# A change to a kernel

A Trainium2 kernel in raw Bass. Each change is traced through the code before it is run; then its result is given, and at the end why.

## The inputs

From the reference program:

~~~python
kernel_name = 'mk_metaformer_d2_conv_nhwc384_r4_db607d'
~~~

The reference program's inputs, by name, type and shape:

~~~text
x: float32 [16, 16, 16, 96]
L0_conv_qkv_w: float32 [288, 96]
L0_conv_qkv_b: float32 [288]
L0_conv_proj_w: float32 [96, 96]
L0_conv_proj_b: float32 [96]
L0_conv_logit_scale: float32 [12, 1, 1]
L0_conv_cpb_w1: float32 [128, 2]
L0_conv_cpb_b1: float32 [128]
L0_conv_cpb_w2: float32 [12, 128]
L0_ffn_W1: float32 [384, 96]
L0_ffn_b1: float32 [384]
L0_ffn_W2: float32 [96, 384]
L0_ffn_b2: float32 [96]
L1_conv_w_q: float32 [96, 96]
L1_conv_b_q: float32 [96]
L1_conv_w_off0: float32 [3, 3, 16, 96]
L1_conv_b_off0: float32 [96]
L1_conv_ln_g: float32 [96]
L1_conv_ln_b: float32 [96]
L1_conv_w_offp: float32 [16, 2]
L1_conv_w_k: float32 [96, 96]
L1_conv_b_k: float32 [96]
L1_conv_w_v: float32 [96, 96]
L1_conv_b_v: float32 [96]
L1_conv_w_o: float32 [96, 96]
L1_conv_b_o: float32 [96]
L1_ffn_gate_w: float32 [96, 4]
L1_ffn_gate_b: float32 [4]
L1_ffn_w1: float32 [4, 96, 384]
L1_ffn_b1: float32 [4, 384]
L1_ffn_w2: float32 [4, 384, 96]
L1_ffn_b2: float32 [4, 96]
~~~

## The kernel

This version passes the check below. Parts that the changes do not touch are left out, as marked.

~~~python
from contextlib import ExitStack
import concourse.bass as bass
from concourse import mybir
F32 = mybir.dt.float32
BF16 = mybir.dt.bfloat16
ALU = mybir.AluOpType
ACT = mybir.ActivationFunctionType
AX = mybir.AxisListType
RMAX = bass.bass_isa.ReduceOp.max
P = 128
IMAGES = 16
SIDE = 16
TOK = SIDE * SIDE
TILES = TOK // P
C = 96
HEADS = 12
HD = C // HEADS
PAIRS = HEADS // 2
SLOT = 64
SPLIT = 6 * HD
MASKROWS = 5
MAXCOL = SPLIT + MASKROWS
# ... lines 23 to 28 left out
QIMG = GROUPS * GIMG
EPSQ = 1e-5
QB = 128.0
LIM = QB - EPSQ
DG = 6
GC = C // DG
EXPERTS = 4
REL = 15 * 15
SHIFT = 4
# ... lines 38 to 45 stand in the diff
        def sb(name, shape, dt=F32):
            return ctx.enter_context(nc.sbuf_tensor(name, shape, dt))
        ident = sb("ident", [P, P])
        identb = sb("identb", [P, P], BF16)
        perm_in = sb("perm_in", [P, P])
        perm_out = sb("perm_out", [P, P])
        flip = sb("flip", [WIN, P])
        mask_q = sb("mask_q", [P, TILES, MASKROWS])
        mask_k = sb("mask_k", [P, TILES, MASKROWS])
# ... lines 55 to 113 left out
        norms = {h: dict(stats=sb(h + "stats", [P, TILES, 6]), mv=sb(h + "mv", [P, TILES, 2]),
                         veps=sb(h + "veps", [P, TILES]), rstd=sb(h + "rstd", [P, TILES])) for h in "ps"}
        f_xn = sb("f_xn", [P, TILES, C])
        b_xn = sb("b_xn", [P, TILES, C])
        f_xnt = sb("f_xnt", [C + 1, TOK])
        b_xnt = sb("b_xnt", [C + 1, TOK])
        xst = sb("xst", [C + 1, TOK])
        sq = sb("sq", [P, TILES, 2, HEADS, HD])
        ss = sb("ss", [P, TILES, 2 * HEADS])
        rn = sb("rn", [P, TILES, 2, HEADS])
        qk = sb("qk", [P, 2, TILES, HEADS, HD])
# ... lines 125 to 130 stand in the diff
        nm = sb("nm", [P, TILES, 2, PAIRS])
        nmr = sb("nmr", [P, TILES, 2, PAIRS])
        prob = sb("prob", [P, 4, 2, TOK])
        ot = sb("ot", [P, 3, TOK])
        rec = sb("rec", [P, TILES, HEADS])
        on = sb("on", [P, TILES, C])
        ont = sb("ont", [C + 1, TOK])
        hb = sb("hb", [P, 3, MT, TOK])
        ycl = sb("ycl", [C, TOK])
        qpad = sb("qpad", [C, 3, SIDE + 2, SIDE])
        tn = sb("tn", [P, TILES, C])
        tnt = sb("tnt", [C, TOK])
        th = sb("th", [C, 2, TOK])
        hat = sb("hat", [C, 2, TOK])
        hatx = sb("hatx", [P, TILES, DG, SIDE])
# ... lines 146 to 154 left out
        ps = ctx.enter_context(nc.psum_tensor("ps", [P, 8, 512], F32))
# ... lines 156 to 162 left out
        xn_dram = nc.dram_tensor("xn_scratch", [TOK, C], F32).ap()
        bt_dram = nc.dram_tensor("bt_scratch", [HEADS, REL], F32).ap()
# ... lines 165 to 171 left out
        def signals(prefix, owner, **counts):
            for k, n in counts.items():
                made[prefix + k] = (Signal(prefix + k, n), owner)
# ... lines 175 to 178 left out
        bias_dma = plain_sem("bias_dma")
        setup_dve = plain_sem("setup_dve")
        setup_pool = plain_sem("setup_pool")
        setup_pe = plain_sem("setup_pe")
        setup_act = plain_sem("setup_act")
        gam = [plain_sem(f"gamma{n}") for n in range(2)]
        gam_all = [plain_sem(f"gamma_all{n}") for n in range(2)]
        gam_ready = [plain_sem(f"gamma_ready{n}") for n in range(2)]
        own_sems = {k: plain_sem(k) for k in ("dve_first", "dve_mid", "dve_last", "dve_sample", "pool_split")}
# ... lines 188 to 194 stand in the diff
        signals("b_", "dve", cl=3, gm=3)
        signals("b_", "act", h=3, y2_sb=3)
        signals("b_", "pe", y2=3)
# ... lines 198 to 205 stand in the diff
        def S(name):
            return made[name][0].sem
        def waits(eng, prefix, i):
            def w(name, k):
                sig = made[prefix + name][0]
                eng.wait_ge(sig.sem, sig.at(i, k))
            return w
        def prime(eng, who):
# ... lines 214 to 216 left out
        settled = {k: plain_sem("settled_" + k) for k in ("sp", "pool", "pe")}
        def settle(eng, who):
            eng.sem_inc(settled[who], 1)
# ... lines 220 to 225 left out
        def run_pass(eng, order, **parts):
            depth = len(parts)
            for j in range(1, depth):
                turn_of(order, {c: p(j - n) for n, (c, p) in enumerate(parts.items()) if j > n})
            with eng.Fori(depth, IMAGES + 1) as j:
                turn_of(order, {c: p(j - n) for n, (c, p) in enumerate(parts.items())})
            for j in range(IMAGES + 1, IMAGES + depth):
                turn_of(order, {c: p(j - n) for n, (c, p) in enumerate(parts.items()) if j - n <= IMAGES})
# ... lines 234 to 236 left out
        class Own:
            def __init__(self, eng, sem):
                self.eng, self.sem, self.n = eng, own_sems[sem], 0
                eng.sem_clear(self.sem)
            def mark(self, ins):
                ins.then_inc(self.sem, 1)
                self.n += 1
                return self.n
            def wait(self, n):
                self.eng.wait_ge(self.sem, n)
            def link(self, ins):
                self.wait(self.mark(ins))
# ... lines 249 to 252 left out
        def _(sp):
            prime(sp, "sp")
            for t, name in loads:
                sp.dma_start(t[:], A[name]).then_inc(weights_in, 16)
            sp.wait_ge(setup_act, 2)
            sp.dma_start(bt_dram, bt_sb[:, :]).then_inc(bt_dma, 16)
            sp.wait_ge(bt_dma, 16)
            for rj in range(8):
                for cj in range(8):
                    src = bt_dram.rearrange("h (r c) -> h r c", c=15)[:, rj:rj + 8, cj:cj + 8]
                    sp.dma_start(ebraw[rj * 8 + cj:rj * 8 + cj + 1, :, :], src).then_inc(bt_dma, 16)
            sp.wait_ge(setup_dve, DSETUP)
            for k in range(3):
                for t in range(TILES):
                    sp.dma_start(bias3[k:k + 1, :, t, :], bpart[:, k, 0:EXPERTS * C].rearrange("p (h n) -> p h n", h=2)).then_inc(bias_dma, 16)
                sp.dma_start(cbias3[k:k + 1, :], bpart[:, k, EXPERTS * C:]).then_inc(bias_dma, 16)
# ... lines 269 to 271 left out
                return ((bass.ds(base + SHIFT * SIDE, P), 0, slice(0, P)),
                        (bass.ds(base + SHIFT * SIDE + P, cut), 1, slice(0, cut)),
                        (bass.ds(base, P - cut), 1, slice(cut, P)))
            def project_a(i):
                w = waits(sp, "a_", i)
                w("xn", 0)
                settle(sp, "sp")
                for rows_, t, part in shifted(i):
# ... lines 280 to 285 stand in the diff
            def finish_a(i):
                w = waits(sp, "a_", i)
                yield
                yield
                w("x1", 1)
                settle(sp, "sp")
                for rows_, t, part in shifted(i):
# ... lines 293 to 299 stand in the diff
                w = waits(sp, "c_", i)
                base = (i - 1) * TOK
                w("xadd", 0)
                settle(sp, "sp")
                sp.dma_start(xraw[:, :, :], x1_dram[bass.ds(base, TOK), :].rearrange("(t p) c -> p t c", p=P)).then_inc(S("c_x_in"), 16)
                yield
                yield
                w("rows_in", 0)
                settle(sp, "sp")
                w("xn", 1)
                settle(sp, "sp")
                sp.dma_start(xn_dram.rearrange("(t p) c -> p t c", p=P), f_xn[:, :, :]).then_inc(S("c_xn_out"), 16)
                for _ in range(ORDER_C.count("o") - 3):
                    yield
                w("t3", 0)
                settle(sp, "sp")
                w("xn_out", 16)
                settle(sp, "sp")
                for g in range(DG):
                    src = xn_dram.rearrange("(r c) (g k) -> r c g k", c=SIDE, g=DG)[:, :, g, :]
                    sp.dma_start(rows[GC * g:GC * g + SIDE, g, :, :], src).then_inc(S("c_rows_in"), 16)
                yield
            def sample_c(i):
                for _ in range(ORDER_C.count("s")):
                    yield
            def attend_c(i):
                for _ in range(ORDER_C.count("a")):
                    yield
            def experts_c(i):
                w = waits(sp, "c_", i)
                base = (i - 1) * TOK
                for _ in range(ORDER_C.count("e") - 1):
                    yield
                w("acc", 2)
                settle(sp, "sp")
                sp.dma_start(out[bass.ds(base, TOK), :].rearrange("(t p) c -> p t c", p=P), acc[:, :, :]).then_inc(S("c_out"), 16)
                yield
            run_pass(sp, ORDER_C, o=offsets_c, s=sample_c, a=attend_c, e=experts_c)
            sp.wait_ge(S("c_out"), (IMAGES + 1) * 16)
        @block.gpsimd
        def _(pool):
# ... lines 341 to 346 left out
            setup(g.memset(stack[:], 0.0))
            setup(g.memset(va[:], 0.0))
            setup(g.memset(rows[:], 0.0))
            setup(g.memset(qpad[:], 0.0))
# ... lines 351 to 353 left out
            pool.wait_ge(setup_pool, 8)
            for t in range(TILES):
                for a, m in ((0, mask_q), (1, mask_k)):
                    setup(g.tensor_copy(stack[:, a, t, :, SPLIT:MAXCOL],
                                        m[:, t:t + 1, :].to_broadcast([P, HEADS, MASKROWS])))
            setup(g.memset(stack[:, 1, :, :, MAXCOL:FULL].rearrange("p t h c -> p (t h) c"), 1.0))
            setup(g.memset(va[:, :, :, HD:HD + 1], 1.0))
            pool.wait_ge(setup_pool, 14)
# ... lines 362 to 404 stand in the diff
                w = waits(pool, "a_", i)
                for _ in range(2):
                    yield
                w("var2", 1)
# ... lines 409 to 415 stand in the diff
            g.partition_all_reduce(ggall[:, 1], gg[:, 1], P, RMAX).then_inc(gam_all[1], 1)
            g.memset(stack[:, :, :, :, SPLIT:MAXCOL], 0.0).then_inc(setup_pool, 1)
            pool.wait_ge(setup_pool, 15)
            def offsets_c(i):
                w = waits(pool, "c_", i)
                yield
                w("var", 1)
                power("p", "c_rstd")
                for _ in range(4):
                    yield
                w("cvar", 1)
                power("p", "c_crstd")
                for _ in range(5):
                    yield
# ... lines 430 to 445 stand in the diff
                w = waits(pool, "c_", i)
                yield
                w("var3", 1)
                power("s", "c_rstd3")
                for _ in range(12):
                    yield
            run_pass(pool, ORDER_C, o=offsets_c, s=sample_c, a=attend_c, e=experts_c)
        @block.vector
        def _(dve):
# ... lines 455 to 467 left out
            setup(v.memset(ont[C:C + 1, :], 1.0))
# ... lines 469 to 480 left out
            for g in range(GROUPS):
                v.tensor_scalar(w1s[:, g1 * g:g1 * (g + 1)], w1[:, g1 * g:g1 * (g + 1)], wmean[0:C, 0, g:g + 1], None, ALU.subtract).then_inc(setup_dve, 1)
                v.tensor_scalar(w2s[:, :, gw * g:gw * (g + 1)], w2[:, :, gw * g:gw * (g + 1)], wmean[:, 1, g:g + 1], None, ALU.subtract).then_inc(setup_dve, 1)
            n[0] += 2 * GROUPS
            setup(v.tensor_copy(bpart[:, 0, :], be2[:]))
            setup(v.tensor_tensor(bres[:], be2[:], bpart[:, 0, :], ALU.subtract))
            setup(v.tensor_copy(bpart[:, 1, :], bres[:]))
            setup(v.tensor_tensor(bpart[:, 2, :], bres[:], bpart[:, 1, :], ALU.subtract))
# ... lines 489 to 493 left out
            def norm(half, own, srcs, eps, ready):
                n = norms[half]
                for t in range(TILES):
                    own.mark(v.bn_stats(n["stats"][:, t, :], srcs[t]))
                own.wait(own.n)
                for t in range(TILES):
                    own.mark(v.bn_aggr(n["mv"][:, t, :], n["stats"][:, t, :]))
                own.wait(own.n)
                v.tensor_scalar(n["veps"][:], n["mv"][:, :, 1], eps, None, ALU.add).then_inc(S(ready), 1)
            def normed(half, dst, srcs):
                n = norms[half]
                for t in range(TILES):
                    ins = v.tensor_scalar(dst[:, t, :], srcs[t], n["mv"][:, t, 0:1], n["rstd"][:, t:t + 1], ALU.subtract, ALU.mult)
# ... lines 507 to 509 left out
            def negmax_parts(own, ts):
                part = lambda k: stack[:, 0, ts, :, MAXCOL + k].rearrange("p t (b a) -> p t a b", a=2)
                own.link(v.tensor_copy(part(0), nm[:, ts]))
                own.link(v.tensor_tensor(nmr[:, ts], nm[:, ts], part(0), ALU.subtract))
                own.link(v.tensor_copy(part(1), nmr[:, ts]))
                return v.tensor_tensor(part(2), nmr[:, ts], part(1), ALU.subtract)
            def divide(own, t, bank):
                o = ps[:, bank, 0:384].rearrange("p (h c) -> p h c", c=32)
                own.link(v.reciprocal(rec[:, t, :], o[:, :, HD]))
                return v.tensor_tensor(on[:, t].rearrange("p (h c) -> p h c", c=HD), o[:, :, 0:HD],
                                       rec[:, t, :].to_broadcast([P, HEADS, HD]), ALU.mult)
            dve.wait_ge(setup_act, ASETUP)
            def project_a(i):
                w = waits(dve, "a_", i)
                own = Own(dve, "dve_first")
                w("x_in", 48)
                v.tensor_copy(kept(i), xin[:])
                norm("p", own, both(xin), 1e-6, "a_var")
                yield
                w("rstd", 1)
                normed("p", f_xn, both(xin)).then_inc(S("a_xn"), 1)
                yield
                w("sq", 2)
# ... lines 533 to 546 stand in the diff
                w = waits(dve, "a_", i)
                own = Own(dve, "dve_mid")
                yield
                for t in range(TILES):
                    w("s", t + 1)
                    own.link(v.tensor_reduce(nm[:, t], ps[:, 2 + 2 * t:4 + 2 * t, 0:PAIRS * WIN].rearrange("p a (b n) -> p a b n", n=WIN),
                                             AX.X, ALU.max, negate=True))
                    negmax_parts(own, slice(t, t + 1)).then_inc(S("a_nm"), 1)
                yield
                yield
                for t in range(TILES):
                    w("exp", t + 1)
# ... lines 559 to 562 left out
            def finish_a(i):
                w = waits(dve, "a_", i)
                own = Own(dve, "dve_last")
# ... lines 566 to 571 left out
                w("proj", 1)
                v.tensor_tensor(xres[:], kept(i), tiles(7, C), ALU.add).then_inc(S("a_x1"), 1)
                w("x1", 1)
                norm("s", own, both(xres), 1e-5, "a_var2")
                yield
                w("rstd2", 1)
                normed("s", b_xn, both(xres)).then_inc(S("a_xn2"), 1)
                yield
                w("y1_sb", 1)
# ... lines 581 to 587 stand in the diff
                dve.wait_ge(gam_all[n], 1)
                own.link(v.tensor_scalar(gs[:, n], ggall[:, n], EPSQ, None, ALU.add))
                own.link(v.reciprocal(gs[:, n], gs[:, n]))
                own.link(v.tensor_scalar(gs[:, n], gs[:, n], QB, None, ALU.mult))
                own.link(v.memset(qs[:], 0.0))
                v.tensor_copy(qs[:, 0:QIMG].rearrange("p (g n) -> p g n", n=GIMG),
                              gs[:, n].to_broadcast([P, GROUPS, GIMG])).then_inc(gam_ready[n], 1)
                dve.wait_ge(gam_ready[n], 1)
            dve.wait_ge(S("a_gm"), IMAGES + 1)
            gammas(0, gm1, qs1)
            with dve.Fori(1, GROUPS + 1) as i:
                own = Own(dve, "dve_first")
                w = waits(dve, "b_", i)
                for u in range(GIMG):
# ... lines 602 to 605 left out
                    own.link(v.tensor_scalar(h0, y1all[:, img].rearrange("p a m n -> p (a m n)"), qs1[:, img], LIM, ALU.mult, ALU.min))
# ... lines 607 to 614 left out
            def offsets_c(i):
                w = waits(dve, "c_", i)
                own = Own(dve, "dve_first")
                own.link(v.tensor_scalar(ycl[:], y2all[:, bass.ds(i - 1, 1), :].rearrange("p a n -> p (a n)"),
# ... lines 619 to 628 left out
                w("rstd", 1)
# ... lines 630 to 637 left out
                w("crstd", 1)
                own.link(normed("p", tn, both(tiles(0, C))))
                row = lambda x: x[:, :].rearrange("p (a c) -> p a c", a=1).to_broadcast([P, TILES, C])
                own.link(v.tensor_tensor(tn[:], tn[:], row(lng), ALU.mult))
# ... lines 642 to 646 left out
                w("tanh", 1)
                flat = lambda x: x[:].rearrange("p a n -> p (a n)")
                own.link(v.scalar_tensor_tensor(flat(th), flat(th), SIDE / 2.0, flat(posc), ALU.mult, ALU.add))
                own.link(v.scalar_tensor_tensor(flat(hat), flat(th), -1.0, flat(th), ALU.mult, ALU.min))
                v.tensor_scalar(flat(hat), flat(hat), 1.0, 0.0, ALU.add, ALU.max).then_inc(S("c_hat"), 1)
                yield
            def sample_c(i):
                w = waits(dve, "c_", i)
                own = Own(dve, "dve_sample")
                for k in range(6):
                    t, b = k // 3, k % 3
                    if k == 0:
                        w("hatx", 1)
                    w("t3", k + 1)
                    hx = hatx[:, t, 2 * b:2 * b + 2, :].rearrange("p g c -> p (g c)")
# ... lines 662 to 668 left out
                    else:
                        own.link(ins)
# ... lines 671 to 674 left out
            def attend_c(i):
                w = waits(dve, "c_", i)
                own = Own(dve, "dve_mid")
# ... lines 678 to 696 left out
            def experts_c(i):
                w = waits(dve, "c_", i)
                own = Own(dve, "dve_last")
# ... lines 700 to 706 left out
                w("rstd3", 1)
                normed("s", b_xn, both(xres)).then_inc(S("c_xn3"), 1)
                yield
                w("gate", 1)
                own.link(v.tensor_copy(sc[:], tiles(7, EXPERTS)))
                own.link(v.tensor_reduce(scm[:], sc[:], AX.X, ALU.max))
                v.tensor_tensor(sc[:], sc[:], scm[:].to_broadcast([P, TILES, EXPERTS]), ALU.subtract).then_inc(S("c_gsub"), 1)
                yield
                w("gexp", 1)
# ... lines 716 to 721 stand in the diff
                    own.mark(v.tensor_tensor(gt[:, t], other, mine, ALU.is_gt))
                    own.mark(v.tensor_tensor(eq[:, t], other, mine, ALU.is_equal))
                own.wait(own.n)
                for t in range(TILES):
# ... lines 726 to 740 stand in the diff
                    w("y", half + 1)
                    for e in range(2):
                        src = acc if half or e else xres
                        for t in range(TILES):
                            ins = v.scalar_tensor_tensor(acc[:, t, :], tiles(7, 2 * C)[:, t, C * e:C * e + C],
                                                         sc[:, t, 2 * half + e:2 * half + e + 1], src[:, t, :], ALU.mult, ALU.add)
                            if e == 0:
                                own.mark(ins)
                        if e == 0:
                            own.wait(own.n)
                    ins.then_inc(S("c_acc"), 1)
                    if half == 0:
                        w("acc", 1)
                        for _ in range(4):
                            yield
                yield
            run_pass(dve, ORDER_C, o=offsets_c, s=sample_c, a=attend_c, e=experts_c)
        @block.scalar
        def _(act):
# ... lines 760 to 768 left out
            act.wait_ge(setup_pe, 4)
            setup(a.copy(bt_sb[:], ps[0:HEADS, 2, 0:REL]))
            act.wait_ge(setup_pe, 5)
            setup(a.activation(ebz[:, 0:6], ps[:, 3, 0:384].rearrange("p (h n) -> p h n", n=WIN), ACT.Tanh, scale=0.5))
            setup(a.activation(ebz[:, 6:12], ps[:, 4, 0:384].rearrange("p (h n) -> p h n", n=WIN), ACT.Tanh, scale=0.5))
            act.wait_ge(setup_dve, DSETUP)
            setup(a.activation(expbias[:], ebz[:].rearrange("p (b a) n -> p a b n", a=2), ACT.Exp))
            setup(a.activation(lscale[:], lscale[:], ACT.Exp))
# ... lines 777 to 784 stand in the diff
                    ins = a.copy(d[:, :, HD * (b + 2):HD * (b + 2) + HD], s_)
                ins.then_inc(ready, 1)
            def turned(w, sig, k, x, t, bank):
                w(sig, k)
                return a.copy(stackt[:, x, :, P * t:P * t + P], bank_bf(bank))
            def project_a(i):
                w = waits(act, "a_", i)
                yield
# ... lines 793 to 808 stand in the diff
                for t in range(TILES):
                    turned(w, "qt", t + 1, 0, t, 2 + 2 * t).then_inc(S("a_qt_sb"), 1)
                    turned(w, "kt", t + 1, 1, t, 3 + 2 * t).then_inc(S("a_kt_sb"), 1)
                yield
                yield
                for t in range(TILES):
                    turned(w, "q2t", t + 1, 0, t, 2 + 2 * t).then_inc(S("a_q2t_sb"), 1)
                yield
                for t in range(TILES):
                    w("st", t + 1)
# ... lines 819 to 823 left out
                for k in range(2):
                    ins = a.copy(ot[:].rearrange("p s (t w n) -> p t s w n", t=TILES, w=2)[:, :, :, k, :],
# ... lines 826 to 828 left out
            def finish_a(i):
                w = waits(act, "a_", i)
                yield
                w("ontp", 1)
                a.copy(ont[0:C, :], ps[0:C, 6, 0:TOK]).then_inc(S("a_ont"), 1)
                yield
                yield
                w("x2t", 1)
                a.copy(b_xnt[0:C, :], ps[0:C, 6, 0:TOK]).then_inc(S("a_x2t_sb"), 1)
                yield
                w("y1", 1)
                for m in range(MT):
                    ins = a.activation(y1all[:, bass.ds(i - 1, 1), m, :].rearrange("p a n -> p (a n)"),
# ... lines 842 to 848 stand in the diff
                for u in range(GIMG):
                    h0 = hb[:, u].rearrange("p m n -> p (m n)")
                    w("cl", u + 1)
                    a.activation(h0, h0, ACT.Gelu).then_inc(S("b_h"), 1)
                for u in range(GIMG):
                    img = bass.ds((i - 1) * GIMG + u, 1)
                    w("y2", u + 1)
                    a.activation(y2all[:, img, k:TOK].rearrange("p a n -> p (a n)"), ps[0:C, u, 0:TOK - k], ACT.Identity, bias=b2[:, 0:1])
                    a.activation(y2all[:, img, 0:k].rearrange("p a n -> p (a n)"), ps[0:C, u, TOK - k:TOK], ACT.Identity,
                                 bias=b2[:, 0:1]).then_inc(S("b_y2_sb"), 1)
            def offsets_c(i):
                w = waits(act, "c_", i)
# ... lines 861 to 863 left out
                a.copy(f_xnt[0:C, :], ps[0:C, 0, 0:TOK]).then_inc(S("c_xnt"), 1)
# ... lines 865 to 868 left out
                a.copy(qpad[:, 0, 1:1 + SIDE, 1:SIDE], qc[:, :, 0:SIDE - 1])
                a.copy(qpad[:, 1, 1:1 + SIDE, :], qc)
                a.copy(qpad[:, 2, 1:1 + SIDE, 0:SIDE - 1], qc[:, :, 1:SIDE]).then_inc(S("c_qpad"), 1)
                w("q_sb", 0)
                a.copy(q_new[:, :], ps[:, 0, TOK:TOK + TILES * C]).then_inc(S("c_q_new"), 1)
# ... lines 874 to 880 left out
                a.copy(tnt[:, :], ps[0:C, 0, 0:TOK]).then_inc(S("c_tnt"), 1)
# ... lines 882 to 884 left out
                yield
                w("mul", 0)
                w("hxt", 1)
                a.copy(hatx[:].rearrange("p t g c -> p (t g c)"), ps[:, 0, 0:2 * C]).then_inc(S("c_hatx"), 1)
                yield
            def sample_c(i):
                w = waits(act, "c_", i)
                w("split", 0)
# ... lines 893 to 900 stand in the diff
                w("kv", 1)
                w("va", 0)
                kv = tiles(1, 2 * C)
# ... lines 904 to 912 stand in the diff
                for t in range(TILES):
                    turned(w, "qt", t + 1, 0, t, 2 + 2 * t).then_inc(S("c_qt_sb"), 1)
                    turned(w, "kt", t + 1, 1, t, 3 + 2 * t).then_inc(S("c_kt_sb"), 1)
                yield
                for u in range(6):
                    yield
                for t in range(TILES):
                    turned(w, "q2t", t + 1, 0, t, 2 + t).then_inc(S("c_q2t_sb"), 1)
                yield
                for u in range(12):
                    w("st", u + 1)
                    if u >= 4:
                        w("pv", u - 3)
                    a.activation(prob[:, u % 4].rearrange("p b n -> p (b n)"), ps[:, 4 + u % 2, :], ACT.Exp,
                                 scale=float(HD) ** -0.5).then_inc(S("c_exp"), 1)
                    if u % 2:
                        yield
                for s in range(3):
                    w("pv", (8, 8, 12)[s])
                    a.copy(ot[:, s, :], ps[:, 2 + s // 2, TOK * (s % 2):TOK * (s % 2) + TOK]).then_inc(S("c_ot"), 1)
                yield
                yield
            def experts_c(i):
                w = waits(act, "c_", i)
                w("ontp", 1)
                a.copy(ont[0:C, :], ps[0:C, 6, 0:TOK]).then_inc(S("c_ont"), 1)
# ... lines 939 to 942 left out
                a.copy(b_xnt[0:C, :], ps[0:C, 6, 0:TOK]).then_inc(S("c_x3t_sb"), 1)
# ... lines 944 to 954 left out
            run_pass(act, ORDER_C, o=offsets_c, s=sample_c, a=attend_c, e=experts_c)
        @block.tensor
        def _(pe):
# ... lines 958 to 961 left out
            def turn(bank, x, t):
                for b in range(PAIRS):
                    ins = m.transpose(bank_bf(bank)[:, b, :], stack[:, x, t].rearrange("p h c -> p (h c)")[:, P * b:P * b + P], identb[:])
# ... lines 965 to 978 left out
                ins = mm(ps[:, 3 + b, 0:384], flip[:], ebraw[:, 6 * b:6 * b + 6, :].rearrange("p h n -> p (h n)"))
            ins.then_inc(setup_pe, 1)
            pe.wait_ge(setup_act, ASETUP)
            pe.wait_ge(setup_dve, DSETUP)
            pe.wait_ge(setup_pool, 14)
            pe.wait_ge(bias_dma, 144)
            def window(t, k):
                return slice(P * t + WIN * k, P * t + WIN * k + WIN)
# ... lines 987 to 994 stand in the diff
                ins.then_inc(S("a_xt"), 1)
                yield
                w("xnt", 1)
# ... lines 998 to 1003 stand in the diff
                w("split", 1)
                w("copies", 1)
                w("ot", 0)
                for t in range(TILES):
                    turn(2 + 2 * t, 0, t).then_inc(S("a_qt"), 1)
                    turn(3 + 2 * t, 1, t).then_inc(S("a_kt"), 1)
                yield
                for t in range(TILES):
                    w("qt_sb", t + 1)
                    w("kt_sb", t + 1)
                    settle(pe, "pe")
# ... lines 1015 to 1026 left out
                for t in range(TILES):
                    w("q2t_sb", t + 1)
                    settle(pe, "pe")
# ... lines 1030 to 1037 left out
                w("va", 1)
                for t in range(TILES):
                    w("prob", t + 1)
                    settle(pe, "pe")
                    for h in range(HEADS):
                        for k in range(2):
# ... lines 1044 to 1046 left out
                            ins = mm(ps[32 * (h % 4):32 * (h % 4) + 32, 2 + k, to:to + WIN], va[r, t, h, :], tile_probs(t)[r, at:at + WIN])
                ins.then_inc(S("a_pv"), 1)
                yield
            def finish_a(i):
                w = waits(pe, "a_", i)
                w("y1_sb", 0)
                w("ot", 1)
                for t in range(TILES):
                    for s in range(3):
                        ins = m.transpose(ps[:, 6 + t, cols(s)], ot[:, s, cols(t)], ident[:])
# ... lines 1057 to 1063 left out
                w("ont", 1)
                for t in range(TILES):
                    ins = mm(tiles(7, C)[:, t, :], ont[:, cols(t)], wproj[:])
                ins.then_inc(S("a_proj"), 1)
                yield
                w("xn2", 1)
                for t in range(TILES):
                    ins = m.transpose(ps[0:C, 6, cols(t)], b_xn[:, t, :], ident[:])
                ins.then_inc(S("a_x2t"), 1)
                yield
                w("x2t_sb", 1)
                for k in range(MT):
# ... lines 1076 to 1082 stand in the diff
                for u in range(GIMG):
                    w("h", u + 1)
                    for k in range(MT):
                        ins = mm(ps[0:C, u, 0:TOK], w2s[:, k, :], hb[:, u, k, :], k == 0, k == MT - 1)
                    ins.then_inc(S("b_y2"), 1)
            pe.wait_ge(S("b_y2_sb"), (GROUPS + 1) * GIMG)
            def offsets_c(i):
                w = waits(pe, "c_", i)
                w("hatx", 0)
# ... lines 1092 to 1102 left out
                w("xnt", 1)
# ... lines 1104 to 1108 left out
                w("qpad", 1)
                w("q_new", 1)
                for t in range(TILES):
                    o = tiles(0, C)[:, t, :]
                    for k in range(9):
                        r0 = 8 * t + k // 3
                        mm(o, qpad[:, k % 3, r0:r0 + 8, :].rearrange("p r c -> p (r c)"), wconv[:, k, :], k == 0, False)
# ... lines 1116 to 1120 left out
                w("cg", 1)
# ... lines 1122 to 1125 left out
                w("tnt", 1)
                for k in range(2):
                    ins = mm(ps[0:C, 0, TOK * k:TOK * k + TOK], woffp[:, k, :], tnt[:])
# ... lines 1129 to 1135 left out
            def sample_c(i):
                w = waits(pe, "c_", i)
# ... lines 1138 to 1147 left out
                for t in range(TILES):
                    ins = m.transpose(ps[0:C, 1, cols(t)], xs[:, t, :], ident[:])
                ins.then_inc(S("c_xst"), 1)
                yield
                w("xst_sb", 1)
                for t in range(TILES):
                    ins = mm(tiles(1, 2 * C)[:, t, :], xst[:, cols(t)], wkv[:])
                ins.then_inc(S("c_kv"), 1)
                yield
# ... lines 1157 to 1162 stand in the diff
                w("on", 0)
                for t in range(TILES):
                    turn(2 + 2 * t, 0, t).then_inc(S("c_qt"), 1)
                    turn(3 + 2 * t, 1, t).then_inc(S("c_kt"), 1)
                yield
                w("qt_sb", 2)
                w("kt_sb", 2)
                for u in range(12):
                    t, pq, a = u // 6, u // 2 % 3, u % 2
# ... lines 1172 to 1184 left out
                w("q2t_sb", 2)
                w("va", 1)
                def values(u):
                    pq, k, a = u // 4, u // 2 % 2, u % 2
                    w("exp", u + 1)
                    for b in range(2):
                        h = 2 * b + a
                        ins = mm(ps[32 * h:32 * h + 32, 2 + pq // 2, TOK * (pq % 2):TOK * (pq % 2) + TOK],
                                 va[:, k, 4 * pq + h, :], prob[:, u % 4, b, :], k == 0, k == 1)
                    ins.then_inc(S("c_pv"), 1)
                for u in range(12):
                    pq, k, a = u // 4, u // 2 % 2, u % 2
                    if u >= 2:
                        w("exp", u - 1)
# ... lines 1199 to 1210 left out
                w("ot", 3)
                for t in range(TILES):
                    for s in range(3):
                        ins = m.transpose(ps[:, 4 + t, cols(s)], ot[:, s, cols(t)], ident[:])
                    ins.then_inc(S("c_otr"), 1)
                yield
            def experts_c(i):
                w = waits(pe, "c_", i)
# ... lines 1219 to 1224 left out
                w("ont", 1)
                for t in range(TILES):
                    ins = mm(tiles(7, C)[:, t, :], ont[:, cols(t)], wo[:])
# ... lines 1228 to 1268 left out
            run_pass(pe, ORDER_C, o=offsets_c, s=sample_c, a=attend_c, e=experts_c)
def _constants():
# ... lines 1271 to 1296 left out
    tb = np.stack(np.meshgrid(d, d, indexing="ij"), axis=-1) / np.float32(7) * np.float32(8)
# ... lines 1298 to 1303 left out
    c["posc"] = np.ascontiguousarray(np.tile(np.stack([y, x], 1), (DG, 1, 1)).astype(np.float32))
# ... lines 1305 to 1362 left out
~~~

## The check

Each version is built for the chip and then run in the instruction-level simulator with its race detector on. The run must end, and the outputs must be finite and agree with the reference within bounds. A version can fail by a data race, a semaphore race, a deadlock, NaN or inf, wrong values, a read of memory that it has not written, or a refusal by the build. The simulator fills memory that was never written with NaN and refuses most reads of bytes that still belong to an earlier tile.

## Change 1, to the kernel above

~~~diff
--- before.py
+++ after.py
@@ -38,8 +38,8 @@
 def spread(**stages):
     rounds = max(stages.values())
     return "".join(p for r in range(rounds) for p, n in stages.items() if (r + 1) * n // rounds > r * n // rounds)
-ORDER_A = spread(f=5, a=5, p=4)
-ORDER_C = spread(e=4, a=3, s=2) + spread(e=9, a=5, s=4, o=7) + spread(a=8, s=3, o=3)
+ORDER_A = spread(a=5, f=5, r=1, p=3)
+ORDER_C = spread(e=4, a=3, s=3, o=2) + spread(e=9, a=5, s=2, o=5) + spread(a=8, s=4, o=3)
 def build_program(nc, A, out):
     ctx = ExitStack()
     with ctx:
@@ -125,6 +125,7 @@
         res = sb("res", [P, 2, TILES, HEADS, HD])
         stack = sb("stack", [P, 2, TILES, HEADS, SLOT], BF16)
         stackt = sb("stackt", [P, 2, PAIRS, TOK], BF16)
+        qkv_sb = sb("qkv_sb", [P, TILES, 3 * C])
         v_new = sb("v_new", [P, TILES, HEADS, HD])
         q_new = sb("q_new", [P, TILES * C])
         va = sb("va", [P, TILES, HEADS, 32])
@@ -188,7 +189,7 @@
         signals("a_", "sp", x_in=48, x1_out=48)
         signals("a_", "dve", var=1, xn=1, ss=1, qk=2, nm=2, prob=2, on=2, x1=1, var2=1, xn2=1, gm=1)
         signals("a_", "pool", rstd=1, rn=1, va=1, split=1, rstd2=1)
-        signals("a_", "act", xnt=1, sq=2, v=2, copies=1, qt_sb=2, kt_sb=2, q2t_sb=2, exp=2, ot=1, ont=1,
+        signals("a_", "act", xnt=1, sq=2, qkv_sb=2, v=1, copies=1, qt_sb=2, kt_sb=2, q2t_sb=2, exp=2, ot=1, ont=1,
                 x2t_sb=1, y1_sb=1)
         signals("a_", "pe", xt=1, qkv=2, qt=2, kt=2, s=2, q2t=2, st=2, pv=1, otr=2, ontp=1, proj=1,
                 x2t=1, y1=1)
@@ -198,8 +199,8 @@
         signals("c_", "sp", x_in=16, xn_out=16, rows_in=16 * DG, out=16)
         signals("c_", "dve", ycl=1, xadd=1, var=1, xn=1, cvar=1, cn=1, hat=1, mul=6, xs=1, nm=12, parts=1,
                 on=2, x3=1, var3=1, xn3=1, gsub=1, acc=2)
-        signals("c_", "pool", rstd=1, crstd=1, va=1, split=1, rstd3=1)
-        signals("c_", "act", xnt=1, qpad=1, q_new=1, cg=1, tnt=1, tanh=1, hatx=1, q_sb=1, xst_sb=1, k_sb=1, v=1,
+        signals("c_", "pool", rstd=1, crstd=1, va=1, qsplit=1, split=1, rstd3=1)
+        signals("c_", "act", xnt=1, qpad=1, q_new=1, cg=1, tnt=1, tanh=1, hatx=1, q_sb=1, xst_sb=1, k_sb=1, v=1, qcopies=1,
                 copies=1, qt_sb=2, kt_sb=2, q2t_sb=2, exp=12, ot=3, ont=1, x3t_sb=1, gexp=1, h=8)
         signals("c_", "pe", yt=1, xt=1, qc=1, q=1, conv=1, tt=1, offs=1, hxt=1, t3=6, xst=1, kv=1,
                 qt=2, kt=2, s=12, q2t=2, st=12, pv=12, otr=2, ontp=1, proj=1, x3t=1, gate=1, h1=8, y=2)
@@ -280,6 +281,8 @@
                     sp.dma_start(xin[part, t, :], A["x"][rows_, :]).then_inc(S("a_x_in"), 16)
                 for _ in range(ORDER_A.count("p")):
                     yield
+            def split_a(i):
+                yield
             def attend_a(i):
                 for _ in range(ORDER_A.count("a")):
                     yield
@@ -293,7 +296,7 @@
                     sp.dma_start(x1_dram[rows_, :], xres[part, t, :]).then_inc(S("a_x1_out"), 16)
                 for _ in range(ORDER_A.count("f") - 2):
                     yield
-            run_pass(sp, ORDER_A, p=project_a, a=attend_a, f=finish_a)
+            run_pass(sp, ORDER_A, p=project_a, r=split_a, a=attend_a, f=finish_a)
             sp.wait_ge(S("a_x1_out"), (IMAGES + 1) * 48)
             sp.wait_ge(gam_ready[1], 1)
             def offsets_c(i):
@@ -362,43 +365,52 @@
             def power(half, ready):
                 n = norms[half]
                 g.tensor_tensor(n["rstd"][:], n["veps"][:], neghalf[:, 0:TILES], ALU.pow).then_inc(S(ready), 1)
-            def values_in(w, rises, ready):
+            def values_in(w, ready):
                 w("pv", 0)
-                w("v", rises)
+                w("v", 1)
                 settle(pool, "pool")
                 g.tensor_copy(va[:, :, :, 0:HD], v_new[:]).then_inc(ready, 1)
-            def split(own, ready):
-                flat = lambda v: v.rearrange("p a t h c -> p (a t h) c")
-                one = lambda v, a: v[:, a].rearrange("p t h c -> p (t h) c")
-                st, rs = flat(stack[:]), flat(res[:])
-                src = flat(qk[:])
-                own.link(g.tensor_copy(st[:, :, 0:HD], src))
-                own.link(g.tensor_tensor(rs, src, st[:, :, 0:HD], ALU.subtract))
-                own.link(g.tensor_copy(st[:, :, HD:2 * HD], rs))
-                q, k, rq, rk = one(stack, 0), one(stack, 1), one(res, 0), one(res, 1)
-                own.mark(g.tensor_tensor(q[:, :, 2 * HD:3 * HD], rq, q[:, :, HD:2 * HD], ALU.subtract))
-                own.mark(g.tensor_tensor(k[:, :, 5 * HD:6 * HD], rk, k[:, :, HD:2 * HD], ALU.subtract))
-                own.mark(g.tensor_copy(q[:, :, 4 * HD:5 * HD], rq))
-                own.wait(own.n)
-                g.tensor_copy(k[:, :, 3 * HD:4 * HD], rk).then_inc(ready, 1)
+            def split(own, which, ready):
+                one = lambda v, x: v[:, x].rearrange("p t h c -> p (t h) c")
+                if len(which) == 2:
+                    one = lambda v, x: v.rearrange("p a t h c -> p (a t h) c")
+                first = which[:1]
+                part = lambda x, k, of=one: of(stack[:], x)[:, :, HD * k:HD * k + HD]
+                for x in first:
+                    own.link(g.tensor_copy(part(x, 0), one(qk[:], x)))
+                    own.link(g.tensor_tensor(one(res[:], x), one(qk[:], x), part(x, 0), ALU.subtract))
+                    own.link(g.tensor_copy(part(x, 1), one(res[:], x)))
+                for x in which:
+                    of = lambda v, x: v[:, x].rearrange("p t h c -> p (t h) c")
+                    own.mark(g.tensor_tensor(part(x, (2, 5)[x], of), of(res[:], x), part(x, 1, of), ALU.subtract))
+                    if x == which[-1]:
+                        own.wait(own.n)
+                    ins = g.tensor_copy(part(x, (4, 3)[x], of), of(res[:], x))
+                    if x == which[-1]:
+                        ins.then_inc(ready, 1)
+                    else:
+                        own.mark(ins)
             def project_a(i):
                 w = waits(pool, "a_", i)
-                own = Own(pool, "pool_split")
                 w("var", 1)
                 power("p", "a_rstd")
                 yield
                 yield
+                w("qk", 0)
                 w("ss", 1)
                 g.tensor_tensor(rn[:].rearrange("p t a h -> p (t a h)"), ss[:].rearrange("p t h -> p (t h)"),
                                 neghalf[:, 0:2 * TILES * HEADS], ALU.pow).then_inc(S("a_rn"), 1)
                 yield
+            def split_a(i):
+                w = waits(pool, "a_", i)
+                own = Own(pool, "pool_split")
                 w("qk", 2)
                 w("q2t", 0)
                 settle(pool, "pool")
-                split(own, S("a_split"))
+                split(own, (0, 1), S("a_split"))
                 yield
             def attend_a(i):
-                values_in(waits(pool, "a_", i), 2, S("a_va"))
+                values_in(waits(pool, "a_", i), S("a_va"))
                 for _ in range(5):
                     yield
             def finish_a(i):
@@ -409,7 +421,7 @@
                 power("s", "a_rstd2")
                 for _ in range(3):
                     yield
-            run_pass(pool, ORDER_A, p=project_a, a=attend_a, f=finish_a)
+            run_pass(pool, ORDER_A, p=project_a, r=split_a, a=attend_a, f=finish_a)
             pool.wait_ge(gam[0], 1)
             g.partition_all_reduce(ggall[:, 0], gg[:, 0], P, RMAX).then_inc(gam_all[0], 1)
             pool.wait_ge(gam[1], 1)
@@ -430,16 +442,21 @@
             def sample_c(i):
                 w = waits(pool, "c_", i)
                 own = Own(pool, "pool_split")
-                for _ in range(8):
-                    yield
-                w("k_sb", 1)
+                for _ in range(5):
+                    yield
                 w("q_sb", 1)
                 w("q2t", 0)
                 settle(pool, "pool")
-                split(own, S("c_split"))
+                split(own, (0,), S("c_qsplit"))
+                for _ in range(3):
+                    yield
+                w("k_sb", 1)
+                w("kt", 0)
+                settle(pool, "pool")
+                split(own, (1,), S("c_split"))
                 yield
             def attend_c(i):
-                values_in(waits(pool, "c_", i), 1, S("c_va"))
+                values_in(waits(pool, "c_", i), S("c_va"))
                 for _ in range(16):
                     yield
             def experts_c(i):
@@ -533,14 +550,17 @@
                 own.link(v.tensor_reduce(ss[:], sq[:].rearrange("p t a h c -> p t (a h) c"), AX.X, ALU.add))
                 v.tensor_scalar(ss[:], ss[:], 1e-24, None, ALU.max).then_inc(S("a_ss"), 1)
                 yield
+            def split_a(i):
+                w = waits(dve, "a_", i)
+                own = Own(dve, "dve_sample")
+                w("qkv_sb", 2)
                 w("rn", 1)
                 for t in range(TILES):
                     own.link(v.tensor_tensor(rn[:, t, 0, :], rn[:, t, 0, :], lscale[:], ALU.mult))
                 w("split", 0)
                 w("copies", 0)
                 for t in range(TILES):
-                    w("v", t + 1)
-                    v.tensor_tensor(qk[:, :, t], ps[:, t, 0:2 * C].rearrange("p (a h c) -> p a h c", a=2, c=HD),
+                    v.tensor_tensor(qk[:, :, t], qkv_sb[:, t, 0:2 * C].rearrange("p (a h c) -> p a h c", a=2, c=HD),
                                     rn[:, t].to_broadcast([P, 2, HEADS, HD]), ALU.mult).then_inc(S("a_qk"), 1)
                 yield
             def attend_a(i):
@@ -581,7 +601,7 @@
                 v.tensor_reduce(gm1[:, bass.ds(i - 1, 1)], y1all[:, bass.ds(i - 1, 1)].rearrange("p a m n -> p (a m n)"),
                                 AX.X, ALU.max, apply_absolute_value=True).then_inc(S("a_gm"), 1)
                 yield
-            run_pass(dve, ORDER_A, p=project_a, a=attend_a, f=finish_a)
+            run_pass(dve, ORDER_A, p=project_a, r=split_a, a=attend_a, f=finish_a)
             def gammas(n, gm, qs):
                 v.tensor_reduce(gg[:, n], gm[:, 0:QIMG].rearrange("p (g n) -> p g n", n=GIMG), AX.X, ALU.max).then_inc(gam[n], 1)
                 own = Own(dve, "dve_first")
@@ -716,6 +736,7 @@
                 own.link(v.tensor_reduce(scs[:], sc[:], AX.X, ALU.add))
                 own.link(v.reciprocal(scs[:], scs[:]))
                 own.link(v.tensor_tensor(sc[:], sc[:], scs[:].to_broadcast([P, TILES, EXPERTS]), ALU.mult))
+                yield
                 for t in range(TILES):
                     other = sc[:, t:t + 1, :].to_broadcast([P, EXPERTS, EXPERTS])
                     mine = sc[:, t, :].to_broadcast([P, EXPERTS, EXPERTS])
@@ -726,15 +747,16 @@
                     own.mark(v.tensor_tensor(eq[:, t], eq[:, t], tri[:], ALU.mult))
                 own.wait(own.n)
                 own.link(v.tensor_tensor(gt[:], gt[:], eq[:], ALU.add))
+                yield
                 own.link(v.tensor_reduce(eq[:, :, :, 0], gt[:], AX.X, ALU.add))
                 own.link(v.tensor_scalar(eq[:, :, :, 0], eq[:, :, :, 0], 1.5, None, ALU.is_lt))
                 own.link(v.tensor_tensor(sc[:], sc[:], eq[:, :, :, 0], ALU.mult))
+                yield
                 own.link(v.tensor_reduce(scs[:], sc[:], AX.X, ALU.add))
                 own.link(v.tensor_scalar(scs[:], scs[:], 1e-9, None, ALU.add))
                 own.link(v.reciprocal(scs[:], scs[:]))
                 own.link(v.tensor_tensor(sc[:], sc[:], scs[:].to_broadcast([P, TILES, EXPERTS]), ALU.mult))
-                for _ in range(4):
-                    yield
+                yield
                 for half in range(2):
                     if half == 0:
                         w("out", 0)
@@ -777,8 +799,9 @@
             setup(a.activation(w1s[:], w1s[:], ACT.Sign))
             setup(a.activation(w2s[:], w2s[:], ACT.Sign))
             act.wait_ge(setup_pool, 14)
-            def copies(ready):
-                for x, b in ((0, 3), (1, 2)):
+            def copies(which, ready):
+                for x in which:
+                    b = (3, 2)[x]
                     d = stack[:, x].rearrange("p t h c -> p (t h) c")
                     s_ = qk[:, x].rearrange("p t h c -> p (t h) c")
                     a.copy(d[:, :, HD * b:HD * b + HD], s_)
@@ -793,16 +816,21 @@
                 w("xt", 1)
                 a.copy(f_xnt[0:C, :], ps[0:C, 0, 0:TOK]).then_inc(S("a_xnt"), 1)
                 yield
+                w("qk", 0)
+                w("v", 0)
                 for t in range(TILES):
                     w("qkv", t + 1)
                     a.activation(sq[:, t].rearrange("p a h c -> p (a h c)"), ps[:, t, 0:2 * C], ACT.Square).then_inc(S("a_sq"), 1)
+                    a.copy(qkv_sb[:, t, :], ps[:, t, 0:3 * C]).then_inc(S("a_qkv_sb"), 1)
+                yield
+            def split_a(i):
+                w = waits(act, "a_", i)
                 w("va", 0)
-                for t in range(TILES):
-                    a.copy(v_new[:, t].rearrange("p h c -> p (h c)"), ps[:, t, 2 * C:3 * C]).then_inc(S("a_v"), 1)
-                yield
+                w("qkv_sb", 2)
+                a.copy(v_new[:].rearrange("p t h c -> p t (h c)"), qkv_sb[:, :, 2 * C:3 * C]).then_inc(S("a_v"), 1)
                 w("q2t", 0)
                 w("qk", 2)
-                copies(S("a_copies"))
+                copies((0, 1), S("a_copies"))
                 yield
             def attend_a(i):
                 w = waits(act, "a_", i)
@@ -842,7 +870,7 @@
                                        ps[:, 6 + m // 2, TOK * (m % 2):TOK * (m % 2) + TOK], ACT.Identity, bias=b1[:, m:m + 1])
                 ins.then_inc(S("a_y1_sb"), 1)
                 yield
-            run_pass(act, ORDER_A, p=project_a, a=attend_a, f=finish_a)
+            run_pass(act, ORDER_A, p=project_a, r=split_a, a=attend_a, f=finish_a)
             with act.Fori(1, GROUPS + 1) as i:
                 w = waits(act, "b_", i)
                 k = SHIFT * SIDE
@@ -893,8 +921,12 @@
                 w("copies", 0)
                 w("q_new", 1)
                 a.copy(qk[:, 0].rearrange("p t h c -> p (t h c)"), q_new[:, :]).then_inc(S("c_q_sb"), 1)
-                for _ in range(6):
-                    yield
+                for _ in range(5):
+                    yield
+                w("q2t", 0)
+                w("q_sb", 1)
+                copies((0,), S("c_qcopies"))
+                yield
                 w("xst", 1)
                 a.copy(xst[0:C, :], ps[0:C, 1, 0:TOK]).then_inc(S("c_xst_sb"), 1)
                 yield
@@ -904,9 +936,9 @@
                 a.copy(qk[:, 1].rearrange("p t h c -> p t (h c)"), kv[:, :, 0:C]).then_inc(S("c_k_sb"), 1)
                 a.copy(v_new[:].rearrange("p t h c -> p t (h c)"), kv[:, :, C:2 * C]).then_inc(S("c_v"), 1)
                 yield
-                w("q2t", 0)
+                w("kt", 0)
                 w("k_sb", 1)
-                copies(S("c_copies"))
+                copies((1,), S("c_copies"))
                 yield
             def attend_c(i):
                 w = waits(act, "c_", i)
@@ -987,8 +1019,7 @@
             def project_a(i):
                 w = waits(pe, "a_", i)
                 yield
-                w("qk", 0)
-                w("v", 0)
+                w("qkv_sb", 0)
                 w("xn", 1)
                 for t in range(TILES):
                     ins = mm(ps[0:C, 0, cols(t)], f_xn[:, t, :], perm_in[:])
@@ -998,6 +1029,7 @@
                 for t in range(TILES):
                     mm(ps[:, t, 0:3 * C], f_xnt[:, cols(t)], wqkv[:]).then_inc(S("a_qkv"), 1)
                 yield
+            def split_a(i):
                 yield
             def attend_a(i):
                 w = waits(pe, "a_", i)
@@ -1076,7 +1108,7 @@
                     ins = mm(ps[:, 6 + k // 2, TOK * (k % 2):TOK * (k % 2) + TOK], w1s[:, cols(k)], b_xnt[0:C, :])
                 ins.then_inc(S("a_y1"), 1)
                 yield
-            run_pass(pe, ORDER_A, p=project_a, a=attend_a, f=finish_a)
+            run_pass(pe, ORDER_A, p=project_a, r=split_a, a=attend_a, f=finish_a)
             with pe.Fori(1, GROUPS + 1) as i:
                 w = waits(pe, "b_", i)
                 w("y2_sb", 0)
@@ -1157,6 +1189,8 @@
                 yield
             def attend_c(i):
                 w = waits(pe, "c_", i)
+                w("qsplit", 1)
+                w("qcopies", 1)
                 w("split", 1)
                 w("copies", 1)
                 w("ot", 0)
~~~

### Trace

1. Diff, in order.
   - `ORDER_A` gains stage `r` and `p` drops to 3. `ORDER_C` moves `s` and `o` turns between segments.
   - `qkv_sb`, [P,2,288] F32, is new.
   - `a_qkv_sb=2`, `c_qsplit=1` and `c_qcopies=1` are new, and `a_v` goes from 2 to 1.
   - SP gets an empty `split_a`.
   - Pool: `values_in` loses a parameter, `split` takes `which`, rn waits `qk` 0, and the A split moves to `r`. The C split is halved (stack, res, qk).
   - DVE: the rn scale and `qk` move to `r`, reading `qkv_sb`. The routing code gets yields.
   - ACT: `copies(which)`, a bank-to-`qkv_sb` copy, and v_new from `qkv_sb`. q copies come early in C.
   - PE: `qkv_sb` 0 replaces `qk`/`v` 0, and attend waits for two more signals.

2. Turn counts in A. Rounds are 5. For p, 3(r+1)//5 rises at r=1,3,4; r rises at r=4. The string is af, afp, af, afp, afrp, with p=3, r=1, a=5, f=5. Project yields: Pool 1+1+1; DVE after norm, xn and ss; ACT empty, xnt, qkv copy; PE empty, xt, qkv; SP by count. All are 3. Each split has one yield.

3. Turn counts in C. s is 3+2+4=9, o is 2+5+3=10, e is 13, a is 16, equal to the old totals. Pool sample: 5+3+1=9. ACT sample: 5, qcopies, xst, kv, copies, hence 9. DVE experts replaced four yields with three separate ones plus one, again 4. The e and a counts per segment are 4/3, 9/5, 0/8 as before, so experts and attend keep their segment alignment.

4. Can PE overwrite banks 0 or 1 while they are read? Their readers are now ACT's copy of bank 0 into `f_xnt`, the ACT `sq` activation and `a.copy(qkv_sb[:, t, :], ps[:, t, 0:3 * C])`. ACT is strict FIFO by the Trainium skill's page on TensorE, and both reads for t=1 stand at or before the second `a_qkv_sb`. `w("qkv_sb", 0)` at image i waits for both rises of i-1 before the xt matmul touches bank 0. The qkv matmul then waits `xnt` 1. DVE no longer reads these banks. Closed.

5. Who frees `qkv_sb` and `sq`? ACT waits `qk` 0 and `v` 0 before either write. `a_qk` of i-1 follows both DVE reads of `qkv_sb`, and follows the linked `ss` reduction, which read `sq`. `a_v` of i-1 follows the v_new copy. The first read is after `w("qkv_sb", 2)` on DVE and on ACT. Image 1 meets primed counts: assuming at(i,k)=i*n+k, consistent with the final `(IMAGES + 1) * 48`, the wait for qk is 2 and the prime is 2.

6. Could that wait deadlock? At j=5 ACT p3 serves image 5 and wants `qk` of image 4, issued in the r turn of the same round. The string has r before p, so every engine issues it first. DVE r needs `rn` and `qkv_sb` of image 4 from j=4's p3, and `split`/`copies` of image 3 from j=4's r. No cycle. At j=1 only project runs; at j=2 split(1) joins; the last split is at j=17 and the last finish at j=19.

7. rn and ss. Pool now writes rn(i) after `w("qk", 0)`, so the DVE scaling and both multiplies of i-1 are complete. DVE writes ss(i) in p3, after r waited `rn` 1 for i-1, so the Pool read of ss is done. The scaling of rn is linked before `qk` reads it.

8. Does deepening A spoil another buffer? f_xn(i) is written after DVE waited `sq` of i-1, which follows PE's xt reads. v_new waits `va` 0, issued by attend's a1 earlier in the same j. qk waits `split` 0 and `copies` 0. stack waits `q2t` 0; all attend turns precede r. `kept(i)` now spans three passes from project to finish instead of two; its definition is left out, so whether it is per image or a ring cannot be read. No verdict rests on it.

9. The order of a and f within a round is swapped. Does an attend turn need the same-numbered finish turn? The one natural tie is `ot`: ACT rewrites it in a5, PE finish reads it in f1, still earlier. Attend's PSUM work is in banks 2-5 and finish's in 6-7. The guard line for `ot` is left out.

10. Pool `split` by hand. For (0,1), `one` is the flattened view before `part` binds it; `first` is (0,), so three linked flat operations cover both halves. Then part(0,2), part(0,4) and part(1,5) are marked, a wait, and part(1,3) raises ready: the old columns exactly. For (0,) the parts are 0, 1, 2, then 4; for (1,) they are 0, 1, 5, then 3. Each wait covers every mark, so the later `sem_clear` meets no pending rise. DVE's `dve_sample` in A is likewise fully waited, and no other A stage uses it.

11. C writes of stack. The q half waits `q2t` 0 on Pool and ACT, because x=0 is turned twice. The k half waits `kt` 0, the only PE turn of x=1. DVE's negmax columns start at MAXCOL, disjoint from the split parts. PE attend waits `qsplit`, `qcopies`, `split` and `copies`, covering the Pool and ACT writers.

12. Does sample turn 6 wait for `q2t` of attend in the same j safely? ACT takes `q2t_sb` in attend turn 8. Segments one and two give a=8 and s=5; a8 is therefore before s6. `kt` comes from a1 and is needed at s9. Closed.

13. qk in C: ACT rewrites qk[:,0] after `split` 0 and `copies` 0. Pool's qk reads in the q half were linked before its k half, so `split` implies them. ACT's q copy precedes its k copy in the FIFO. Offsets against sample: segment one is e, easo, eas, easo, so s1 precedes o1 and `q_sb` 0 is met. Segment three ends a, s, o, so `mul` 0 and `t3` 0 at o10 follow s9.

14. Operand legality: `qkv_sb` is SBUF F32 starting at partition 0, and the v copy is [P,2,96] on both sides. Routing yields cut between linked operations on buffers used by experts alone. Growth is 2304 bytes per partition; the total cannot be formed.

15. Weighing: no fault follows from the printed lines. The riskiest new access is ACT's write of `qkv_sb` against DVE's and its own previous reads, closed by `w("qk", 0)` and `w("v", 0)`. The unprinted `kept` remains the doubt. The forecast is a pass.

Verdict before the run: it passes the check (chance of passing: 83 in 100).

### Result

The version passed the check.

## Why change 1 passed

A near version failed with a semaphore race:

~~~text
SemaphoreRace: Pool (I-570) clears semaphore 117:pool_split from 8 to 0 but is not ordered after these increments of it, which may then land after it:
  Pool (I-564) (incremented it to 8)
~~~

From that version to this one:

~~~diff
--- before.py
+++ after.py
@@ -40,5 +40,5 @@
     return "".join(p for r in range(rounds) for p, n in stages.items() if (r + 1) * n // rounds > r * n // rounds)
 ORDER_A = spread(a=5, f=5, r=1, p=3)
-ORDER_C = spread(e=4, a=3, s=3, o=2) + spread(e=9, a=5, s=4, o=5) + spread(a=8, s=2, o=3)
+ORDER_C = spread(e=4, a=3, s=3, o=2) + spread(e=9, a=5, s=2, o=5) + spread(a=8, s=4, o=3)
 def build_program(nc, A, out):
     ctx = ExitStack()
@@ -384,4 +384,6 @@
                     of = lambda v, x: v[:, x].rearrange("p t h c -> p (t h) c")
                     own.mark(g.tensor_tensor(part(x, (2, 5)[x], of), of(res[:], x), part(x, 1, of), ALU.subtract))
+                    if x == which[-1]:
+                        own.wait(own.n)
                     ins = g.tensor_copy(part(x, (4, 3)[x], of), of(res[:], x))
                     if x == which[-1]:
~~~

The easiest place to break was the rewritten `split`. Each `Own` starts with `eng.sem_clear(self.sem)`, so every marked increment must be covered by a wait or an explicit drain before the next image's `Own`. In this version `if x == which[-1]: own.wait(own.n)` stands before the last `g.tensor_copy`, whose own rise goes to `ready`.

Count for C: the q half links three and marks `part(0, 2)`, reaching 4. The k half links three, reaching 7, and marks `part(1, 5)`, reaching 8. The wait for 8 follows.

The near version lacks these two lines. Its message names an increment to 8 on `pool_split` and a clear from 8 to 0 that is not ordered after it. That is the `part(1, 5)` `tensor_tensor`, likely against the clear in `sample_c` for the next image. The q half's mark at 4 was covered by the k half's waits for 5 and above; in C only the final mark stayed open.

The deciding rule, from the message: a clear must be ordered after every earlier increment, and for an increment on a compute instruction, as here, issue on the same Pool queue does not give that order. The two versions also differ in `ORDER_C`; the message does not involve it, and either edit alone was not run.

On a chip. No chip run of this version is shown, and a pass in the simulator leaves that open.

The trace in hindsight. Step 10 decided the matter: it put the wait after all marks and concluded that "the later `sem_clear` meets no pending rise". The near version lacks exactly that wait, and the recount to 8 in C agrees with step 10; the A split reaches 6. Step 15 named `qkv_sb` as the riskiest access instead, a different place from the one that the near run exposes.



Steps 8 and 9 rested on left-out lines for `kept` and the `ot` guard, and step 12 on a PE turn for `q2t` that is not printed. Step 5 assumed the form of `at`. The pass settles these doubts for the simulator's check only.

To carry over. When a helper that marks a counted semaphore is split or reordered, recount its marks for each call form and confirm that a wait for the last mark stands before the next clear, even on the same Pool queue.
